# Reordering the tensor engine's epilogue: the last group's down products, the next-to-last group's FFN products and the last router

A Trainium2 kernel in raw Bass, reviewed for correctness before it was run.

## The reference

~~~python
import numpy as np
import jax
import jax.numpy as jnp
def _softmax(x, axis=-1):
    return jax.nn.softmax(x, axis=axis)
def _gelu(x):
    return jax.nn.gelu(x, approximate=True)
def _silu(x):
    return jax.nn.silu(x)
def _sigmoid(x):
    return jax.nn.sigmoid(x)
def _layernorm(x, axis=-1, eps=1e-05):
    m = jnp.mean(x, axis=axis, keepdims=True)
    v = jnp.var(x, axis=axis, keepdims=True)
    return (x - m) / jnp.sqrt(v + eps)
def _scatter_add(tgt, idx, src, axis=0):
    return tgt.at[idx].add(src)
def _segment_sum(src, seg, n):
    return jax.ops.segment_sum(src, seg, n)
kernel_name = 'mk_adaln_ffn_d1_seqx_r8_59a6c9'
def setup_inputs(seed: int=0):
    np.random.seed(seed)
    _w = jnp.asarray
    def _rec_inputs():
        import jax
        import jax.numpy as jnp
        _rk = jax.random.key(seed)
        x = 7.22e-05 + 1 * jax.random.normal(jax.random.fold_in(_rk, 1), (16, 128, 128), jnp.float32)
        _lenS = 128 - jax.random.randint(jax.random.fold_in(_rk, 7), (16,), 0, max(1, 128 // 4) + 1, jnp.int32)
        _lenS2 = 128 - jax.random.randint(jax.random.fold_in(_rk, 8), (16,), 0, max(1, 128 // 4) + 1, jnp.int32)
        cond_64 = -0.104238 + 1.01173 * jax.random.normal(jax.random.fold_in(_rk, 11), (16, 64), jnp.float32)
        return (x, cond_64)
    x, cond_64 = _rec_inputs()
    def _L0_cond_setup():
        import jax, jax.numpy as jnp
        import numpy as np
        B, S, H = (4, 256, 128)
        E = 8
        M = 64
        K = 2
        N_SHARED = 2
        SM = M * N_SHARED
        G = 64
        GE_TEMP = 1.0
        ALPHA = 0.001
        SEQ_AUX = True
        NORM_TOPK = True
        COS_TEMP = 0.78
        CONS_ALPHA = 0.01
        LEAKY_SLOPE = 0.01
        EPS_COS = 1e-08
        def _leaky(x):
            return jnp.where(x >= 0, x, LEAKY_SLOPE * x)
        def _moe_forward(hidden_states, g, wt, wg, w_gate, w_up, w_down, sw_gate, sw_up, sw_down):
            b, s, h = hidden_states.shape
            x = hidden_states.reshape(-1, h)
            T = x.shape[0]
            logits_h = x @ wt.T
            logits_g = g @ wg.T
            logits_g = jnp.repeat(logits_g, s, axis=0)
            logits = (logits_h + logits_g / GE_TEMP) / (1.0 + 1.0 / GE_TEMP)
            scores = jax.nn.softmax(logits, axis=-1)
            topk_w, topk_idx = jax.lax.top_k(scores, K)
            if K > 1 and NORM_TOPK:
                topk_w = topk_w / (topk_w.sum(-1, keepdims=True) + 1e-20)
            onehot = jax.nn.one_hot(topk_idx.reshape(b, s * K), E, dtype=jnp.float32)
            ce = onehot.sum(1) / (s * K / E)
            aux_loss = (ce * scores.reshape(b, s, E).mean(1)).sum(1).mean() * ALPHA
            gp = _leaky(jnp.einsum('th,ehm->etm', x, w_gate))
            up = jnp.einsum('th,ehm->etm', x, w_up)
            y_all = jnp.einsum('etm,emh->eth', gp * up, w_down)
            y_sel = y_all[topk_idx, jnp.arange(T)[:, None], :]
            y = (y_sel * topk_w[..., None]).sum(1).reshape(b, s, h)
            p = _leaky(hidden_states @ sw_gate) * (hidden_states @ sw_up) @ sw_down
            y = y + p
            num = jnp.sum(y * p, -1)
            den = jnp.maximum(jnp.linalg.norm(y, axis=-1), EPS_COS) * jnp.maximum(jnp.linalg.norm(p, axis=-1), EPS_COS)
            closs = CONS_ALPHA * jnp.mean(num / den / (1.0 + COS_TEMP))
            return (y, aux_loss + closs)
        key = jax.random.key(seed)
        ks = jax.random.split(key, 12)
        sh = 1.0 / np.sqrt(H)
        sm = 1.0 / np.sqrt(M)
        ssm = 1.0 / np.sqrt(SM)
        sg = 1.0 / np.sqrt(G)
        return {'hidden_states': jax.random.normal(ks[0], (B, S, H), jnp.float32), 'g': jax.random.normal(ks[1], (B, G), jnp.float32), 'wt': jax.random.uniform(ks[2], (E, H), jnp.float32, -sh, sh), 'wg': jax.random.uniform(ks[3], (E, G), jnp.float32, -sg, sg), 'w_gate': jax.random.uniform(ks[4], (E, H, M), jnp.float32, -sh, sh), 'w_up': jax.random.uniform(ks[5], (E, H, M), jnp.float32, -sh, sh), 'w_down': jax.random.uniform(ks[6], (E, M, H), jnp.float32, -sm, sm), 'sw_gate': jax.random.uniform(ks[7], (H, SM), jnp.float32, -sh, sh), 'sw_up': jax.random.uniform(ks[8], (H, SM), jnp.float32, -sh, sh), 'sw_down': jax.random.uniform(ks[9], (SM, H), jnp.float32, -ssm, ssm)}
    _L0_cond_all = _L0_cond_setup()
    _L0_cond_in = {k: v for k, v in _L0_cond_all.items() if k in ('wt', 'wg', 'w_gate', 'w_up', 'w_down', 'sw_gate', 'sw_up', 'sw_down')}
    del _L0_cond_all
    def _L0_ffn_setup():
        import jax, jax.numpy as jnp
        import numpy as np
        N_BLOCKS = 16
        BLOCK = 32
        TOP_K = N_BLOCKS // 4
        key = jax.random.key(seed)
        ks = jax.random.split(key, 7)
        D, H = (128, 512)
        s = lambda k, shape, scale: jax.random.normal(k, shape, dtype=jnp.float32) * scale
        return {'x': s(ks[0], (4, 512, D), 1.0), 'w_router': s(ks[1], (D, N_BLOCKS), 0.03), 'b_router': s(ks[2], (N_BLOCKS,), 0.01), 'w1': s(ks[3], (H, D), 0.03), 'b1': s(ks[4], (H,), 0.01), 'w2': s(ks[5], (D, H), 0.03), 'b2': s(ks[6], (D,), 0.01)}
    _L0_ffn_all = _L0_ffn_setup()
    _L0_ffn_in = {k: v for k, v in _L0_ffn_all.items() if k in ('w_router', 'b_router', 'w1', 'b1', 'w2', 'b2')}
    del _L0_ffn_all
    return {'x': x, 'cond_64': cond_64, 'L0_cond_wt': _L0_cond_in['wt'], 'L0_cond_wg': _L0_cond_in['wg'], 'L0_cond_w_gate': _L0_cond_in['w_gate'], 'L0_cond_w_up': _L0_cond_in['w_up'], 'L0_cond_w_down': _L0_cond_in['w_down'], 'L0_cond_sw_gate': _L0_cond_in['sw_gate'], 'L0_cond_sw_up': _L0_cond_in['sw_up'], 'L0_cond_sw_down': _L0_cond_in['sw_down'], 'L0_ffn_w_router': _L0_ffn_in['w_router'], 'L0_ffn_b_router': _L0_ffn_in['b_router'], 'L0_ffn_w1': _L0_ffn_in['w1'], 'L0_ffn_b1': _L0_ffn_in['b1'], 'L0_ffn_w2': _L0_ffn_in['w2'], 'L0_ffn_b2': _L0_ffn_in['b2']}
def reference(x, cond_64, L0_cond_wt, L0_cond_wg, L0_cond_w_gate, L0_cond_w_up, L0_cond_w_down, L0_cond_sw_gate, L0_cond_sw_up, L0_cond_sw_down, L0_ffn_w_router, L0_ffn_b_router, L0_ffn_w1, L0_ffn_b1, L0_ffn_w2, L0_ffn_b2):
    import jax
    import jax.numpy as jnp
    def _L0_cond_ref(hidden_states, g, wt, wg, w_gate, w_up, w_down, sw_gate, sw_up, sw_down):
        import jax, jax.numpy as jnp
        import numpy as np
        B, S, H = (4, 256, 128)
        E = 8
        M = 64
        K = 2
        N_SHARED = 2
        SM = M * N_SHARED
        G = 64
        GE_TEMP = 1.0
        ALPHA = 0.001
        SEQ_AUX = True
        NORM_TOPK = True
        COS_TEMP = 0.78
        CONS_ALPHA = 0.01
        LEAKY_SLOPE = 0.01
        EPS_COS = 1e-08
        def _leaky(x):
            return jnp.where(x >= 0, x, LEAKY_SLOPE * x)
        def _moe_forward(hidden_states, g, wt, wg, w_gate, w_up, w_down, sw_gate, sw_up, sw_down):
            b, s, h = hidden_states.shape
            x = hidden_states.reshape(-1, h)
            T = x.shape[0]
            logits_h = x @ wt.T
            logits_g = g @ wg.T
            logits_g = jnp.repeat(logits_g, s, axis=0)
            logits = (logits_h + logits_g / GE_TEMP) / (1.0 + 1.0 / GE_TEMP)
            scores = jax.nn.softmax(logits, axis=-1)
            topk_w, topk_idx = jax.lax.top_k(scores, K)
            if K > 1 and NORM_TOPK:
                topk_w = topk_w / (topk_w.sum(-1, keepdims=True) + 1e-20)
            onehot = jax.nn.one_hot(topk_idx.reshape(b, s * K), E, dtype=jnp.float32)
            ce = onehot.sum(1) / (s * K / E)
            aux_loss = (ce * scores.reshape(b, s, E).mean(1)).sum(1).mean() * ALPHA
            gp = _leaky(jnp.einsum('th,ehm->etm', x, w_gate))
            up = jnp.einsum('th,ehm->etm', x, w_up)
            y_all = jnp.einsum('etm,emh->eth', gp * up, w_down)
            y_sel = y_all[topk_idx, jnp.arange(T)[:, None], :]
            y = (y_sel * topk_w[..., None]).sum(1).reshape(b, s, h)
            p = _leaky(hidden_states @ sw_gate) * (hidden_states @ sw_up) @ sw_down
            y = y + p
            num = jnp.sum(y * p, -1)
            den = jnp.maximum(jnp.linalg.norm(y, axis=-1), EPS_COS) * jnp.maximum(jnp.linalg.norm(p, axis=-1), EPS_COS)
            closs = CONS_ALPHA * jnp.mean(num / den / (1.0 + COS_TEMP))
            return (y, aux_loss + closs)
        y, _ = _moe_forward(hidden_states, g, wt, wg, w_gate, w_up, w_down, sw_gate, sw_up, sw_down)
        return y
    def _L0_ffn_ref(x, w_router, b_router, w1, b1, w2, b2):
        import jax, jax.numpy as jnp
        import numpy as np
        N_BLOCKS = 16
        BLOCK = 32
        TOP_K = N_BLOCKS // 4
        orig_shape = x.shape
        D = orig_shape[-1]
        xf = x.reshape(-1, D)
        prob = jax.nn.softmax(xf @ w_router + b_router, axis=-1)
        _, idx = jax.lax.top_k(prob, TOP_K)
        mask = (idx[:, :, None] == jnp.arange(N_BLOCKS)[None, None, :]).any(axis=1)
        mask = mask.astype(x.dtype)
        w1b = w1.reshape(N_BLOCKS, BLOCK, D)
        b1b = b1.reshape(N_BLOCKS, BLOCK)
        w2b = jnp.transpose(w2.reshape(D, N_BLOCKS, BLOCK), (1, 2, 0))
        h = jax.nn.relu(jnp.einsum('nd,ebd->neb', xf, w1b) + b1b[None])
        y = jnp.einsum('neb,ebd,ne->nd', h, w2b, mask)
        y = y + b2[None, :]
        return y.reshape(orig_shape)
    x = x + _L0_ffn_ref(_L0_cond_ref(x, cond_64, L0_cond_wt, L0_cond_wg, L0_cond_w_gate, L0_cond_w_up, L0_cond_w_down, L0_cond_sw_gate, L0_cond_sw_up, L0_cond_sw_down), L0_ffn_w_router, L0_ffn_b_router, L0_ffn_w1, L0_ffn_b1, L0_ffn_w2, L0_ffn_b2)
    return x
_drawn_inputs = setup_inputs
def setup_inputs(seed=0):
    import zlib
    import numpy as np
    out = dict(_drawn_inputs(seed))
    spreads = {}
    factors = {'cond_64': 6.856,
     'L0_cond_wt': 6.63,
     'L0_cond_wg': 6.896,
     'L0_cond_w_gate': 6.073,
     'L0_cond_w_up': 5.474,
     'L0_cond_w_down': 5.494,
     'L0_cond_sw_gate': 5.087,
     'L0_cond_sw_up': 4.745,
     'L0_cond_sw_down': 4.731,
     'L0_ffn_w_router': 4.828,
     'L0_ffn_b_router': 8.0,
     'L0_ffn_w1': 5.083,
     'L0_ffn_b1': 200.0,
     'L0_ffn_w2': 4.16,
     'L0_ffn_b2': 200.0}
    for name, (base, spread) in spreads.items():
        noise = np.random.default_rng([zlib.crc32(name.encode()), seed]).standard_normal(out[name].shape)
        drawn = base * np.exp(spread * noise) if base else spread * noise
        out[name] = jnp.asarray(drawn.astype(out[name].dtype))
    for name, factor in factors.items():
        out[name] = (out[name] * factor).astype(out[name].dtype)
    return out
~~~

## The kernel before

This version passed the check below.

Parts that the change does not touch are left out, as marked.

~~~python
from contextlib import ExitStack
import concourse.bass as bass
from concourse import mybir
N_TOK, D, E, M, G, B = 2048, 128, 8, 64, 64, 16
HID, NB = 512, 16
TOKENS = 512
GROUPS = N_TOK // TOKENS
TILES = N_TOK // 128
TG = TOKENS // 128
EC = E * M // 128
MC = EC + 1
FC = HID // 128
TOP2 = 4
PAD = 8 - TOP2
PENALTY = -(2.0 ** 127)
TINY = 2.0 ** -126
IDENT, IOTA, WT, WR, B2, WG, COND, SMALL_COLS = (sum((128, E, E, NB, 1, E, B)[:i]) for i in range(8))
NEG, BR, DIAG, SEL_W, SEL_P, SEL_COLS = (sum((1, NB, B * E, EC * 128, HID)[:i]) for i in range(6))
def build(nc: bass.Bass, x_t, w_in, w_down, w1_t, w2_t, small, select, out):
    f32, f32r = mybir.dt.float32, mybir.dt.float32r
    ALU, ACT, AX = mybir.AluOpType, mybir.ActivationFunctionType, mybir.AxisListType
    ctx = ExitStack()
    with ctx:
        def sb(name, shape, dt=f32):
            return ctx.enter_context(nc.sbuf_tensor(name, shape, dt))
        def sem(name):
            return ctx.enter_context(nc.semaphore(name))
# ... lines 28 to 51 left out
        Y, Y_LAST = ((sb(f"{n}_hi", [128, TOKENS], f32r), sb(f"{n}_lo", [128, TOKENS], f32r)) for n in ("y", "y_last"))
# ... lines 53 to 70 left out
        bank = [ctx.enter_context(nc.psum_tensor(f"bank{i}", [128, TOKENS], f32)) for i in range(8)]
# ... lines 72 to 77 left out
        W_ROW_BANKS = (4, 5, 5, 5)
# ... lines 79 to 104 left out
        POOL_LEAKY = ((0, 2),)
# ... lines 106 to 110 left out
        WIN = ((0, 1), (1, 2), (2, 3), (3, MC))
        LATER = ((wdn_raw, wdn_hi, wdn_lo, wdn_in), (w1_raw, w1_hi, w1_lo, w1_in), (w2_raw, w2_hi, w2_lo, w2_in))
# ... lines 113 to 583 left out
        def _(pe):
# ... lines 585 to 602 left out
                    tile_logits(L1_BANKS[part], E, t - PART1[part].start, t, x_hi, x_lo, wt_hl)
            def route_condition(part):
                ts = PART1[part]
                nc.tensor.matmul(logits(L1_BANKS[part], 0, ts.stop - ts.start, E)[:, :, 0, :], ones[:, :],
                                 bdiag[:, ts, :], start=False, stop=True,
                                 skip_group_check=True).then_inc(logit1_ready, 1)
            def turn_weights(g):
                for t in range(TG):
                    last = nc.tensor.transpose(bank[W_ROW_BANKS[g]][0:2 * E, t * 128:(t + 1) * 128],
                                               w_tok[:, g * TG + t, :].bitcast(f32), ident)
                last.then_inc(w_turned, 1)
            def weights_in(c, up):
                at = (2 * c + up) * 128
                return win_hi[:, at:at + 128], win_lo[:, at:at + 128]
            def gate_product(g, c, banks=G_BANKS):
                product(bank[banks[c]][:, :], *weights_in(c, 0), group(x_hi, g), group(x_lo, g),
                        True, True).then_inc(g_ready, 1)
            def up_product(g, c, banks=U_BANKS):
                product(bank[banks[c]][:, :], *weights_in(c, 1), group(x_hi, g), group(x_lo, g),
                        True, True).then_inc(u_ready, 1)
            def weight_product(g, c, banks=W_BANKS):
                nc.tensor.matmul(bank[banks[c]][:, :], sel_w[:, c * 128:(c + 1) * 128], group(w_row, g),
                                 start=True, stop=True).then_inc(wb_ready, 1)
            def loop_gate(g, c):
                pe.wait_ge(gate_ready, MC * g + c)
                gate_product(g, c)
            def loop_up(g, c):
                (hi, lo), up = weights_in(c, 1), bank[U_BANKS[c]]
                nc.tensor.matmul(up[:, :], hi, group(x_hi, g), start=True, stop=False)
                nc.tensor.matmul(up[:, :], lo, group(x_hi, g), start=False, stop=False)
                if c < EC:
                    pe.wait_ge(h_done, EC * g + c)
                nc.tensor.matmul(up[:, :], hi, group(x_lo, g), start=False, stop=True).then_inc(u_ready, 1)
                if c < EC:
                    weight_product(g, c)
            def chunk(g, c):
                loop_gate(g, c)
                loop_up(g, c)
            def down(g, c):
                at = slice(c * 128, (c + 1) * 128)
                pe.wait_ge(h_hi_ready, MC * g + c + 1)
                nc.tensor.matmul(y_bank[:, :], wdn_hi[:, at], h_hi[:, c, :], start=(c == 0), stop=False)
                nc.tensor.matmul(y_bank[:, :], wdn_lo[:, at], h_hi[:, c, :], start=False, stop=False)
                pe.wait_ge(h_lo_ready, MC * g + c + 1)
                last = nc.tensor.matmul(y_bank[:, :], wdn_hi[:, at], h_lo[:, c, :], start=False, stop=(c == MC - 1))
                if c == MC - 1:
                    last.then_inc(y_ready, 1)
            def router2(g, y=Y, b=4):
                pe.wait_ge(y_hi_ready, g + 1)
                pe.wait_ge(y_lo_ready, g + 1)
                for t in range(TG):
                    tile_logits(b, NB, t, t, *y, wr_hl)
                nc.tensor.matmul(logits(b, 0, TG, NB)[:, :, 0, :], ones[0:1, :],
                                 sel_sb[0:1, BR:DIAG].unsqueeze(1).to_broadcast([1, TG, NB]),
                                 start=False, stop=True, skip_group_check=True).then_inc(logit2_ready, 1)
            def turn_penalties(f):
                pe.wait_ge(pen_ready, f + 1)
                for t in range(TG):
                    last = nc.tensor.transpose(turn_bank[0:NB, t * 128:(t + 1) * 128], pen[:, t, :], ident)
                last.then_inc(pen_turned, 1)
            def ffn_up(c, banks=Z_BANKS, y=Y):
                at = slice(c * 128, (c + 1) * 128)
                product(bank[banks[c]][:, :], w1_hi[:, at], w1_lo[:, at], y[0][:, :], y[1][:, :], True, False)
            def penalise(c, banks=Z_BANKS):
                nc.tensor.matmul(bank[banks[c]][:, :], sel_p[:, c * 128:(c + 1) * 128], pen_row[:, :],
                                 start=False, stop=True).then_inc(z_ready, 1)
            def ffn_down_hi(f, c, bank=o_bank):
                at = slice(c * 128, (c + 1) * 128)
                pe.wait_ge(r_hi_ready, FC * f + c + 1)
                nc.tensor.matmul(bank[:, :], w2_hi[:, at], r_hi[:, c, :], start=(c == 0), stop=False)
                nc.tensor.matmul(bank[:, :], w2_lo[:, at], r_hi[:, c, :], start=False, stop=False)
            def ffn_down_lo(f, c, bank=o_bank):
                at = slice(c * 128, (c + 1) * 128)
                pe.wait_ge(r_lo_ready, FC * f + c + 1)
                last = nc.tensor.matmul(bank[:, :], w2_hi[:, at], r_lo[:, c, :], start=False, stop=(c == FC - 1))
                if c == FC - 1:
                    last.then_inc(o_ready, 1)
            def ffn_down(f, c):
                ffn_down_hi(f, c)
                ffn_down_lo(f, c)
            def body(g):
                f = g - 2
                chunk(g, 0)
                down(g - 1, 3)
                turn_penalties(f)
                pe.wait_ge(gu_done, MC * g)
                ffn_up(0)
                loop_gate(g, 1)
                pe.wait_ge(pen_row_ready, f + 1)
                ffn_up(1)
                penalise(0)
                penalise(1)
                loop_up(g, 1)
                down(g - 1, 4)
                for c in (2, 3):
                    pe.wait_ge(r_lo_ready, FC * f + c - 1)
                    ffn_up(c)
                    penalise(c)
                chunk(g, 2)
                ffn_down(f, 0)
                ffn_down(f, 1)
                router2(g - 1)
                chunk(g, 3)
                down(g, 0)
                ffn_down(f, 2)
                ffn_down(f, 3)
                chunk(g, 4)
                down(g, 1)
                down(g, 2)
            pe.wait_ge(small_in, 16)
            nc.tensor.matmul(o_bank[0:B, 0:E], cond_sb, wg_sb, start=True, stop=True).then_inc(lg_ready, 1)
            pe.wait_ge(router_lo_ready, 1)
            pe.wait_ge(ones_ready, 1)
            route_group(0, 0)
            pe.wait_ge(bdiag_ready, 1)
            route_condition(0)
            pe.wait_ge(w0_lo_ready, 1)
            gate_product(0, 0, G_BANKS_0)
            up_product(0, 0, U_BANKS_0)
            pe.wait_ge(w_lo_ready, 1)
            gate_product(0, 1, G_BANKS_0)
            up_product(0, 1, U_BANKS_0)
            pe.wait_ge(w_lo_ready, 2)
            pe.wait_ge(gate_ready, 1)
            gate_product(0, 2, G_BANKS_0)
            pe.wait_ge(w_tok_ready, 2)
            turn_weights(0)
            up_product(0, 2, U_BANKS_0)
            pe.wait_ge(w_row_ready, 1)
            pe.wait_ge(sel_w_ready, 1)
            weight_product(0, 0, W_BANKS_0)
            weight_product(0, 1, W_BANKS_0)
            pe.wait_ge(w_lo_ready, 3)
            pe.wait_ge(gate_ready, 2)
            gate_product(0, 3, G_BANKS_0)
            pe.wait_ge(gu_done, 1)
            up_product(0, 3, U_BANKS_0)
            route_group(1, 1)
            pe.wait_ge(h_done, 1)
            weight_product(0, 2, W_BANKS_0)
            pe.wait_ge(gate_ready, 3)
            gate_product(0, 4, G_BANKS_0)
            route_group(1, 2)
            pe.wait_ge(gu_done, 2)
            up_product(0, 4, U_BANKS_0)
            pe.wait_ge(h_done, 2)
            weight_product(0, 3, W_BANKS_0)
            route_group(1, 3)
            route_condition(1)
            pe.wait_ge(gate_ready, 4)
            gate_product(1, 0, G_BANKS_1)
            pe.wait_ge(gu_done, 4)
            up_product(1, 0)
            pe.wait_ge(gate_ready, 5)
            gate_product(1, 1, G_BANKS_1)
            pe.wait_ge(gu_done, 5)
            up_product(1, 1)
            pe.wait_ge(w_lo_ready2, 1)
            pe.wait_ge(step1, STEPS1 + 1)
            down(0, 0)
            down(0, 1)
            pe.wait_ge(gate_ready, 6)
            gate_product(1, 2, G_BANKS_1)
            pe.wait_ge(gu_done, 6)
            up_product(1, 2)
            for c in range(2, MC):
                down(0, c)
            pe.wait_ge(w_tok_ready, 4)
            turn_weights(1)
            pe.wait_ge(gate_ready, 7)
            gate_product(1, 3, G_BANKS_1)
            pe.wait_ge(w_row_ready, 2)
            pe.wait_ge(h_done, 4)
            weight_product(1, 0, W_BANKS_1)
            weight_product(1, 1, W_BANKS_1)
            router2(0, b=6)
            turn_weights(2)
            pe.wait_ge(gu_done, 7)
            up_product(1, 3)
            pe.wait_ge(h_done, 5)
            weight_product(1, 2, W_BANKS_1)
            pe.wait_ge(gate_ready, 8)
            gate_product(1, 4, G_BANKS_1)
            pe.wait_ge(w_row_ready, 3)
            turn_weights(3)
            pe.wait_ge(h_done, 6)
            weight_product(1, 3, W_BANKS_1)
            pe.wait_ge(w_row_ready, 4)
            up_product(1, 4)
            pe.wait_ge(step2, 1)
            down(1, 0)
            down(1, 1)
            down(1, 2)
            pe.wait_ge(w_row_ready, GROUPS)
            pe.wait_ge(sel_p_ready, 1)
            pe.wait_ge(w_lo_ready2, 3)
            with pe.Fori(2, GROUPS) as g:
                body(g)
            g = GROUPS - 1
            f = g - 1
            down(g, 3)
            ffn_up(0, Z_BANKS_4)
            ffn_up(1, Z_BANKS_4)
            turn_penalties(f)
            pe.wait_ge(gate_ready, MC * GROUPS)
            ffn_up(2, Z_BANKS_4)
            pe.wait_ge(pen_row_ready, f + 1)
            for c in range(3):
                penalise(c, Z_BANKS_4)
            down(g, 4)
            ffn_up(3, Z_BANKS_4)
            penalise(3, Z_BANKS_4)
            router2(g, Y_LAST)
            ffn_down(f, 0)
            ffn_down(f, 1)
            f = g
            ffn_up(0, Z_BANKS_5, Y_LAST)
            pe.wait_ge(r_lo_ready, FC * f)
            for c in range(1, FC):
                ffn_up(c, Z_BANKS_5, Y_LAST)
            turn_penalties(f)
            ffn_down(f - 1, 2)
            pe.wait_ge(pen_row_ready, f + 1)
            for c in range(3):
                penalise(c, Z_BANKS_5)
            ffn_down(f - 1, 3)
            penalise(3, Z_BANKS_5)
            for c in range(FC):
                ffn_down_hi(f, c, y_bank)
            for c in range(FC):
                ffn_down_lo(f, c, y_bank)
def kernel(x, cond_64, L0_cond_wt, L0_cond_wg, L0_cond_w_gate, L0_cond_w_up, L0_cond_w_down, L0_cond_sw_gate,
           L0_cond_sw_up, L0_cond_sw_down, L0_ffn_w_router, L0_ffn_b_router, L0_ffn_w1, L0_ffn_b1, L0_ffn_w2,
           L0_ffn_b2):
    import numpy as np
    import concourse.bacc as bacc
    from concourse.bass_utils import run_bass_kernel_spmd
    def arr(a):
        return np.asarray(a)
    def columns(w):
        return arr(w).transpose(1, 0, 2).reshape(D, E * M)
    def rows(a, n):
        return np.pad(a, ((0, n - a.shape[0]), (0, 0)))
    gate = np.concatenate([columns(L0_cond_w_gate), arr(L0_cond_sw_gate)], 1).reshape(D, MC, 1, 128)
    up = np.concatenate([columns(L0_cond_w_up), arr(L0_cond_sw_up)], 1).reshape(D, MC, 1, 128)
    w_down = np.concatenate([arr(L0_cond_w_down).reshape(E * M, D), arr(L0_cond_sw_down)], 0)
    identity = np.eye(128, dtype=np.float32)
    descending = np.broadcast_to(np.arange(E, 0, -1, dtype=np.float32), (128, E))
    minus_last = np.zeros((NB + 2, 1), np.float32)
    minus_last[-1] = -1
    diagonal = np.repeat(np.eye(B, dtype=np.float32), E, axis=1)
    expert_of = np.tile(np.repeat(np.eye(E, dtype=np.float32), M, axis=1), (2, 1))
    block_of = np.repeat(np.eye(NB, dtype=np.float32), HID // NB, axis=1)
    b1 = arr(L0_ffn_b1).reshape(1, HID)
    arrays = {
        "x_t": arr(x).reshape(N_TOK, D).T,
        "w_in": np.concatenate([gate, up], 2).reshape(D, 2 * MC * 128),
        "w_down": w_down.reshape(MC, 128, D).transpose(1, 0, 2).reshape(128, MC * D),
        "w1_t": arr(L0_ffn_w1).T,
        "w2_t": arr(L0_ffn_w2).T.reshape(FC, 128, D).transpose(1, 0, 2).reshape(128, FC * D),
        "small": np.concatenate([identity, descending, arr(L0_cond_wt).T, arr(L0_ffn_w_router),
                                 arr(L0_ffn_b2).reshape(D, 1), rows(arr(L0_cond_wg).T, 128),
                                 rows(arr(cond_64).T, 128)], 1),
        "select": np.concatenate([minus_last, rows(arr(L0_ffn_b_router).reshape(1, NB), NB + 2),
                                  rows(diagonal, NB + 2), rows(expert_of, NB + 2),
                                  np.concatenate([block_of, b1, b1], 0)], 1),
    }
    nc = bacc.Bacc("TRN2", target_bir_lowering=False, num_devices=1)
    arrays = {n: np.ascontiguousarray(a) for n, a in arrays.items()}
    args = [nc.dram_tensor(n, a.shape, mybir.dt.from_np(a.dtype), kind="ExternalInput").ap()
            for n, a in arrays.items()]
    args.append(nc.dram_tensor("out", (D, N_TOK), mybir.dt.float32, kind="ExternalOutput").ap())
    build(nc, *args)
    r = run_bass_kernel_spmd(nc, [arrays], core_ids=[0])
    return r.results[0]["out"].T.reshape(16, 128, 128)
~~~

## The change

The epilogue after the loop drains the pipeline: it finishes the last group's MoE down projection, runs the FFN for group 2 and then for group 3. The change gives the tensor engine work that needs no fresh result from other engines while it would otherwise wait. Two FFN up products are issued ahead of `down(g, 3)`, which waits for the split halves of chunk 3. The first FFN down product is issued ahead of the last router, which waits for the last `y`. The set of products and their accumulation order within each bank stay the same.

~~~diff
--- before.py
+++ after.py
@@ -799,11 +799,11 @@
             with pe.Fori(2, GROUPS) as g:
                 body(g)
             g = GROUPS - 1
             f = g - 1
-            down(g, 3)
             ffn_up(0, Z_BANKS_4)
             ffn_up(1, Z_BANKS_4)
+            down(g, 3)
             turn_penalties(f)
             pe.wait_ge(gate_ready, MC * GROUPS)
             ffn_up(2, Z_BANKS_4)
             pe.wait_ge(pen_row_ready, f + 1)
@@ -811,10 +811,10 @@
                 penalise(c, Z_BANKS_4)
             down(g, 4)
             ffn_up(3, Z_BANKS_4)
             penalise(3, Z_BANKS_4)
+            ffn_down(f, 0)
             router2(g, Y_LAST)
-            ffn_down(f, 0)
             ffn_down(f, 1)
             f = g
             ffn_up(0, Z_BANKS_5, Y_LAST)
             pe.wait_ge(r_lo_ready, FC * f)
~~~

## The check

The check is the build for the chip, then a run in the instruction-level simulator with its race detector on. The run must end, and the outputs must be finite and agree with the reference within bounds. The ways it can end:

A. it passes
B. a data race: two accesses to the same memory (SBUF, PSUM or DRAM) that nothing orders, a PSUM bank conflict among them
C. a semaphore race: a wait that different increments can meet, or an increment or clear that is not ordered with a wait and can change what the wait sees
D. deadlock or hang: instructions wait on each other for ever, whether the build finds the cycle, the simulator stops, or the run times out
E. NaN or inf turns up in an output or on the way
F. wrong values: finite, but they differ from the reference by more than the check allows
G. a read of memory that was never written or still holds another tile's data, or an access out of bounds
H. the build refuses the kernel: no space, an operand or instruction that the hardware rules do not allow, or a check of the builder such as low-precision accumulation
I. the chip stops the program with an error

## The review, before the run

With `GROUPS = 4` and `MC = 5`, the epilogue has g = 3 and f = 2. Only the tensor engine's order changes, so the question is which waits no longer stand in front of which PSUM writes.

**Operands of the moved `ffn_up` calls: safe.** They read `Y` for group 2. `router2(2)` in `body(3)` already waited for `y_hi_ready` and `y_lo_ready` >= 3. Group 3 goes to `Y_LAST`. The `w1` halves were covered by `w_lo_ready2` before the loop.

**Destination banks of the moved `ffn_up` calls: doubtful.** `ffn_up` contains no wait, and its first matmul clears and overwrites the bank. Before the change, `down(3, 3)` stood in front with `h_hi_ready` and `h_lo_ready` >= 19. That proves chunk 3's h is finished, so its up bank and its weight bank have been read. After the change the latest h wait is that of `down(3, 2)`, which is 18.

The bank lists are not shown, but the waits limit them.
- Gate: `loop_gate` waits for every earlier gate, which points to one bank, G.
- Weight: `loop_up` waits for `EC * g + c`, which points to one bank, W.
- Up: the group 1 waits (`gu_done` 4, 5, 6, 7) fit two alternating banks a and b. `up_product(1, 4)` follows `w_row_ready` 4, which fits bank 5.
- `y_bank`, `o_bank` and bank 4 (router logits, probably also the penalty turn) make eight.

At the start of the epilogue:
- `y_bank` is accumulating and `o_bank` is needed for f = 2.
- Bank 4 holds logits until `pen_ready` 3, which is waited for only later, in `turn_penalties`.
- G and bank 5 hold chunk 4. `gate_ready` 20 is waited for just before `ffn_up(2)`, and `down(g, 4)` precedes `ffn_up(3)`.
- That leaves a, b and W for `Z_BANKS_4[0]` and `[1]`.

Bank a held chunk 2 and is free after `down(3, 2)`. Bank b holds up(3, 3) until its gate-up product, and W holds weight(3, 3) until h(3, 3). Two distinct banks out of these three must include b or W.

Of chunk 3, `gate_ready` >= 19 in `loop_gate(3, 4)` shows only that the gate was consumed. `chunk(3, 4)` has no `h_done` wait because c = EC. In `loop_up(3, 3)`, `h_done` >= 15 covers chunk 2, and up(3, 3) is signalled after that. Only an engine that computes h_lo(3, 2) after the gate-up product of (3, 3) would close the gap. If h_lo runs on another engine, such as GpSimd, nothing orders the read before the write. The prologue uses explicit `gu_done` waits for such reuse, and the body has `pe.wait_ge(gu_done, MC * g)` before its own `ffn_up(0)`. No such wait was added here.

**`ffn_down(2, 0)` before `router2`: probably safe.** It waits for `r_hi_ready` and `r_lo_ready` >= 9. These follow `penalise(0)`, which is issued earlier. A deadlock needs a consumer that waits for the last logits before computing r(2, 0), which is unlikely because those z values come first. The write to `o_bank` needs output 1 to have been read. It no longer follows `y_hi_ready` 4, but it still follows h 20, `gate_ready` 20 and r 9. The loop body depends on similar order.

**Bank 4: safe if it is also the turn bank.** `pen_row_ready` 3 still precedes `router2(3)`.

**Counts: unchanged.** Each product and each increment still occurs once. `down(3, 3)` still precedes `down(3, 4)`, so `y_ready` keeps its meaning. `ffn_up(0, Z_BANKS_5)` still follows `r_lo_ready` 10.

**Numerics, shapes and build: unchanged.** Sums in each bank keep their order. No matmul starting a group in `o_bank` or `y_bank` moves into another open group there.

The least trusted place is `ffn_up(1, Z_BANKS_4)` (or `ffn_up(0, ...)`) without chunk 3's h wait in front of it. The Trainium skill's PSUM page says the hardware does not arbitrate accesses to a shared bank, so a semaphore has to.

A 35%, B 53%, C 1%, D 4%, E 1%, F 4%, G 1%, H 0.5%, I 0.5%.

Forecast: B.

## The result

The version failed with a data race.

~~~text
PsumBankConflict: PSUM bank conflict (core 0): PE WRITE(bank2) and the earlier DVE READ(bank2) both use PSUM bank 2, partitions 0-31, and nothing orders them: the earlier instruction is DVE instruction #150 and engine PE is only synchronized with DVE instructions through #147. Two engines may not access one 2048-byte PSUM bank within the same 32-partition quadrant at the same time, reads included and whether or not their bytes overlap (here partitions 0-127 on DVE and 0-127 on PE): the bank is one single-ported RAM per partition and the hardware does not arbitrate. On trn2 the NEFF runs to completion and NRT reports TRAINIUM_NC_ERROR_TYPE_PSUM_COLLISION (NRT_EXEC_COMPLETED_WITH_ERR, code 1004), a colliding read can return corrupted data and a colliding Activation or DVE write is mostly dropped; measured for every pairing of a PE write, an Activation read or write and a DVE read or write in one block, clean across quadrants and across banks. Order the two with a semaphore wait, or put them on different banks. (neuron-cc's scheduler fences such pairs, in a pass concourse does not run; Tile serializes the accesses to each PSUM bank.)
Prior Instruction I-624 : DVE TensorTensor wait:S[act_g_done]>=R[DVE_tmp_590] out=[dt.float32@gu_set+1536:[[2048, 128], [1, 512]]] in=[dt.float32@bank2_set:[[512, 128], [1, 512]], dt.float32@act_g_set+1536:[[2560, 128], [1, 512]]] op=AluOpType.mult  update:S[gu_done]++1
Current Instruction I-1135 :  PE Matmult out=[dt.float32@bank2_set:[[512, 128], [1, 512]]] in=[dt.float32r@y_hi_set:[[512, 128], [1, 512]], dt.float32r@w1_hi_set+128:[[512, 128], [1, 128]]] start_tensor_calc=True stop_tensor_calc=False tile_size=(128, 128) tile_position=(0, 0) 
~~~

## The repair

A later version passed the same check. Against the failing version:

~~~diff
--- before.py
+++ after.py
@@ -795,18 +795,19 @@
             down(1, 2)
             pe.wait_ge(w_row_ready, GROUPS)
             pe.wait_ge(sel_p_ready, 1)
             pe.wait_ge(w_lo_ready2, 3)
             with pe.Fori(2, GROUPS) as g:
                 body(g)
             g = GROUPS - 1
             f = g - 1
             ffn_up(0, Z_BANKS_4)
+            pe.wait_ge(h_done, EC * GROUPS)
             ffn_up(1, Z_BANKS_4)
             down(g, 3)
             turn_penalties(f)
             pe.wait_ge(gate_ready, MC * GROUPS)
             ffn_up(2, Z_BANKS_4)
             pe.wait_ge(pen_row_ready, f + 1)
             for c in range(3):
                 penalise(c, Z_BANKS_4)
             down(g, 4)
~~~

## Why

The fault is the missing order between the DVE's read of the last group's chunk 3 up product and the tensor engine's next write of the same bank. It comes from moving `down(g, 3)` below `ffn_up(1, Z_BANKS_4)`.

The message names both sides. The prior instruction is a DVE multiply that reads `bank2_set` and `act_g_set+1536`, writes `gu_set+1536` and increments `gu_done`. The offset 1536 is 3 * 512, so this is chunk 3. The current instruction is a matmul with `start_tensor_calc=True` into bank 2, reading `y_hi_set` and `w1_hi_set+128`. That is the first matmul of an `ffn_up(1, ...)` on `Y`.

The waits point to the epilogue call rather than the one in `body`. Before the body's `ffn_up(1)` stands `pe.wait_ge(gu_done, MC * g)`. In trip g = 3 this is 15, five increments for each of groups 0 to 2, so every earlier group's chunk 3 read is covered. The trip's own chunk 3 is issued later. What remains is chunk 3 of group 3 against `ffn_up(1, Z_BANKS_4)`.

The tensor engine's latest waits on h and on the gate before that call are these:
- `loop_up(3, 3)` waits for `h_done` >= 4 * 3 + 3 = 15, which is chunk 2 of group 3. `chunk(3, 4)` has no `h_done` wait, because of `if c < EC`.
- `loop_gate(3, 4)` waits for `gate_ready` >= 19. That concerns the gate, not the DVE's read of the up bank.
- `down(3, 2)` waits for `h_hi_ready` and `h_lo_ready` >= 5 * 3 + 2 + 1 = 18, which is chunk 2 again.

None of these reaches the DVE multiply of chunk 3. The tool says the same: the read is DVE instruction #150 and PE is synchronized only through #147.

In the passing version `down(g, 3)` came first and waited for 19 on both counters. The split halves of h for chunk 3 cannot exist before chunk 3's gu product, so that wait also covered the bank read. It protected h by its wording and bank 2 by its position.

The repair adds one line before `ffn_up(1, Z_BANKS_4)`: `pe.wait_ge(h_done, EC * GROUPS)`. The value is 16, which by the four increments per group is chunk 3 of group 3. The h product takes the gu product as its input, so the DVE has left bank 2 by then. The code that computes h is left out above, so this link is inferred, but the repaired version passed. The line adds a real order and so cures the fault. `down(g, 3)` stays in its later place, so the reordering is kept. A more direct wait on `gu_done` >= 5 * 3 + 4 = 19 should also serve, if `gu_done` is raised in chunk order (not run).

The repair leaves `ffn_up(0, Z_BANKS_4)` ahead of the new wait and keeps `ffn_down(f, 0)` ahead of `router2(g, Y_LAST)`. Since it passed, neither of those has to do with this fault.

The evidence does not show the contents of `U_BANKS` and `Z_BANKS_4` apart from bank 2, nor which wait gave synchronization through #147.

## On a chip

It can do harm on a chip. By the Trainium skill's PSUM page the hardware does not arbitrate: an overlap of the matmul write with the DVE read raises a collision error (status 1004) and the read can return wrong data, and by the code a matmul that lands before the read replaces the up product with FFN partial sums. Nothing shown tells whether the two meet in the timing of a real run.

## The review in hindsight

The review was right in letter and place. The step that decided it was to ask what `down(3, 3)` had proved by standing in front: "That proves chunk 3's h is finished, so its up bank and its weight bank have been read." It then counted the waits that were left: 18 in `down(3, 2)`, 15 on `h_done`, and 19 on `gate_ready`, which "shows only that the gate was consumed". With the bank lists left out, it used the remaining waits to argue that two of three banks "must include b or W". It named `ffn_up(1, Z_BANKS_4)`, or else `ffn_up(0, ...)`, as least trusted, and the tool reported the bank holding chunk 3's up product.

One step was too strong: "Only an engine that computes h_lo(3, 2) after the gate-up product of (3, 3) would close the gap." Other waits could have closed it too. `down(3, 2)` also waits for `h_hi_ready` >= 18, and `ffn_down(f, 2)` and `ffn_down(f, 3)` in `body(3)` wait for r counts of 7 and 8 after chunk 3 is issued. A DVE instruction behind any of these, placed after the multiply, would have supplied the order. The tool's "through #147" shows that none did.

## What to carry to other kernels

When a call that contains a wait moves later, list everything that wait proved, including PSUM reads that finish on the way to the signalled result. Then check every read and write that now runs ahead of it. For each such write that reuses a bank, name the last reader on each other engine and find a wait whose count reaches that reader's trip and chunk; a wait one chunk short gives no order unless its signal is known to be raised after that read. If only the bank read matters, an earlier signal on the same chain, raised after that read, can replace the moved wait and keep the overlap, as the repair's `h_done` wait did.
